# A change to a kernel

A Trainium2 kernel in raw Bass. Each change is traced through the code before it is run; then its result is given, and at the end why.

## The inputs

The reference program's inputs, by name, type and shape:

~~~text
x: float32 [4, 256, 256]
ctx_1024: float32 [4, 4096, 256]
L0_xattn_Wq: float32 [256, 256]
L0_xattn_bq: float32 [256]
L0_xattn_Wk: float32 [256, 256]
L0_xattn_bk: float32 [256]
L0_xattn_Wv: float32 [256, 256]
L0_xattn_bv: float32 [256]
L0_xattn_Wh: float32 [256, 256]
L0_xattn_bh: float32 [256]
L0_attn_Wqkv: float32 [256, 768]
L0_attn_bqkv: float32 [768]
L0_attn_Wout: float32 [256, 256]
L0_attn_bout: float32 [256]
L0_attn_omega: float32 [2, 16, 16, 32]
L0_attn_quad_nodes: float32 [2]
L0_attn_quad_weights: float32 [2]
L0_ffn_w_gate: int32 [768, 256]
L0_ffn_w_up: int32 [768, 256]
L0_ffn_w_down: int32 [256, 768]
~~~

## The kernel

This version passes the check below. Parts that the changes do not touch are left out, as marked.

~~~python
import concourse.bass as bass
from concourse import mybir
from contextlib import ExitStack
FP32 = mybir.dt.float32
FP32R = mybir.dt.float32r
BF16 = mybir.dt.bfloat16
INT32 = mybir.dt.int32
ALU = mybir.AluOpType
ACT = mybir.ActivationFunctionType
AX = mybir.AxisListType
B, S, D = 4, 256, 256
T = 4096
H = 16
DH = D // H
P = 128
CI = D // P
ST = S // P
CH = 512
NCH = T // CH
TT = CH // P
GH = 4
G = H // GH
STEPS = TT * G
PAIRS = TT // 2
QUAD = 2 * 2
M, R = 32, 2
F = R * M
HID = 768
HB = HID // P
EPS = 1e-5
ROOT_SEED, ROOT_STEPS = float(0x5F3759DF), 3
QUANT = 1.0 / 127.0
# ... lines 33 to 35 left out
HALF = H // CI
ROWS = P // 2
# ... lines 38 to 45 left out
DEN_LEAST, DEN_MOST = 2.0 ** -40, 2.0 ** 40
# ... lines 47 to 51 left out
SETUP_STEP = 5 * STEPS
UNITS = {0: ("k", 0, 0), 1: ("k", 0, 1), 4: ("k", 1, 0), 5: ("k", 1, 1),
         8: ("v", 0, 0), 10: ("v", 1, 0), 12: ("v", 2, 0), 13: ("v", 3, 0)}
VECTOR_ONLY = ("ln0", "kbd0", "kbd1", "qcopy", "qcopy0", "fullmax", "o", "ss0", "ss1", "norm0", "norm1",
               *(f"gate{k}" for k in range(HB)))
HEAD = ["ln0", "ln0T", "q", "kbd0", "max0", "max1", "kbd1", "max2", "max3", "maxT"]
# ... lines 58 to 74 stand in the diff
WIDE_QUADS = {AT[n] // QUAD for n in WIDE}
ACT_BEHIND = {n: 1 - AT[n] % 2 if AT[n] // QUAD in WIDE_QUADS else QUAD - 1 - AT[n] % QUAD for n in FEATS + GATES}
NEEDS = {"maxT": "max3", "oT0": "o", "oT1": "o", "qk1": "ln1T", "v": "ln1T", "qkT0": "norm0", "qkT1": "norm1",
         **{n: "qkT1" for n in FEATS}, **{f"A{p}": "qkT1" for p in range(H // 2)},
         **{f"pv{g}": f"A{2 * g + 1}" for g in range(G)}, "o2T0": "pv3", "o2T1": "pv3",
         **{f"gu{k}": f"gate{k - 2}" if k >= 2 else "ln2T" for k in range(HB)},
         **{f"max{n}": f"kbd{n // 2}" for n in range(4)}}
class Signals(dict):
# ... lines 83 to 93 left out
    def __init__(self, sem, prefix, head):
        for name in self.NAMES:
            self[name] = sem(prefix + name)
        self["k_stacked"] = [sem(prefix + "k_stacked0"), sem(prefix + "k_stacked1")]
# ... lines 98 to 103 left out
    def at(self, kind, clock, name):
        heads, tails, is_tail = clock
# ... lines 106 to 114 left out
    def ready(self, clock, name, banks):
        stages, products = self.stages["operand"][clock[2]], self.stages["product"][clock[2]]
        i, k = stages.index(name), products.index(name)
        need = NEEDS.get(name)
        i = stages.index(need) if need in stages else i - 1
        if k >= banks:
            i = max(i, stages.index(products[k - banks]))
        return self.at("operand", clock, stages[i])
class Interleaved(Signals):
    def __init__(self, sem, prefix):
        super().__init__(sem, prefix, HEAD)
# ... lines 126 to 132 stand in the diff
            self.rank[kind] = {s: i + 1 for i, s in enumerate(members)}
    def at(self, kind, clock, name):
        return self.rank[kind][(clock[1] if clock[2] else clock[0], name)]
    def ready(self, clock, name, banks):
        batch = clock[1] if clock[2] else clock[0]
        mine = TAIL if clock[2] else HEAD
        need = NEEDS.get(name) or mine[mine.index(name) - 1]
        least = self.rank["operand"][(batch, need)]
        products = [s for s in self.order if s in self.rank["product"]]
# ... lines 142 to 147 left out
BS = NCH * STEPS
STACKED = 16 * SLOTS
Q_STACKED = 16 * SLOTS
def stages_of(b, step):
    tails = [(b - 1, n) for n in TAIL if b and AT[n] == step]
    heads = [(b + 1, n) for n in HEAD if b + 1 < B and HEAD_AT[n] == step]
    return tails + heads
def perceiver(nc, x, ctxT, wqT, bq, wkT, bk, wvT, bv, whT, bh, wqkv, bqkv, wout, bout,
              omega, nodes, weights, wgT, wuT, wdT, out):
    ctx = ExitStack()
    with ctx:
        def sb(name, shape, dt=FP32):
            return ctx.enter_context(nc.sbuf_tensor(name, shape, dt))
        def sem(name):
            return ctx.enter_context(nc.semaphore(name))
# ... lines 163 to 166 left out
        oscr = scratch("oscr", [H, S, DH], FP32)
        wk = [sb("wk_hi", [P, CI, D], FP32R), sb("wk_lo", [P, CI, D], FP32R)]
        wv = [sb("wv_hi", [P, CI, D], FP32R), sb("wv_lo", [P, CI, D], FP32R)]
        wq_sb, wh_sb, wout_sb = sb("wq_sb", [P, CI, D]), sb("wh_sb", [P, CI, D]), sb("wout_sb", [P, CI, D])
        wqkv_sb = sb("wqkv_sb", [P, CI, 3 * D])
        wg_r, wu_r, wd_sb = sb("wg", [P, CI, HID], FP32R), sb("wu", [P, CI, HID], FP32R), sb("wd_sb", [P, HB, D])
        om_sb = sb("om_sb", [P, CI, P])
# ... lines 174 to 177 left out
        bh_sb, bout_sb = sb("bh_sb", [P, D]), sb("bout_sb", [P, D])
        bqkv_sb = sb("bqkv_sb", [P, 3 * D])
        node, weight = sb("node", [P, 1]), sb("weight", [P, 1])
        node_neg, clip_most, clip_least = sb("node_neg", [P, 1]), sb("clip_most", [P, 1]), sb("clip_least", [P, 1])
        node_amp = sb("node_amp", [P, R])
        feat_weight = sb("feat_weight", [P, 1])
        head_mask = sb("head_mask", [P, H // 2])
        half_power, root_power = sb("half_power", [P, ST]), sb("root_power", [P, R])
        ident = sb("ident", [P, P])
        ident_heads = sb("ident_heads", [P, DH, HALF])[:, :, :]
        causal = sb("causal", [P, 3 * P])
# ... lines 189 to 202 left out
        den_in = sb("den_in", [P, 2, H])
        den_ok = sb("den_ok", [P, 2])
        verdict, verdict_int = sb("verdict", [1, 1]), sb("verdict_int", [1, 1], INT32)
        xs, xn = sb("xs", [P, ST, D]), sb("xn", [P, ST, D])
        xh, xhT = sb("xh", [P, ST, D]), sb("xhT", [P, CI, S])
        xT = sb("xT", [P, CI, S])
        stats, mv = sb("stats", [P, ST, 6]), sb("mv", [P, ST, 2])
        veps, rstd = sb("veps", [P, ST]), sb("rstd", [P, ST])
        rden = sb("rden", [P, H])
        y = sb("y", [P, ST, D])
        chunk_max = y[:, 0, :].rearrange("p (t h c) -> p t h c", t=ST, c=NCH)
        qk = sb("qk", [P, ST, 2 * D])
        o_sb = qk[:, :, :].rearrange("p t (g s) -> p (t g) s", s=S)
        v1 = sb("v1", [P, ST, H, DH + 1])
        ss, rnorm = sb("ss", [P, ST, 2 * H]), sb("rnorm", [P, ST, 2 * H])
        qkT = sb("qkT", [P, 4, S])
        feat = sb("feat", [P, 2, 2, 2, S])
        kfeat = sb("kfeat", [P, 2, 2, S])
        amat = sb("amat", [P, GH, 3 * P])
# ... lines 222 to 226 left out
        hid = flat_amat.rearrange("p (k s) -> p k s", s=S)
        x_parts = [sb("x_hi", [P, CI, S], FP32R)[:, :, :], sb("x_lo", [P, CI, S], FP32R)[:, :, :]]
        gate_e, up = kfeat[:, 0, :, :], kfeat[:, 1, :, :]
        wstage = feat_flat
        wq_rows = kfeat_flat[:, 0:CI * D]
        ps_s = [ctx.enter_context(nc.psum_tensor(f"ps_s{i}", [P, 1024], FP32)) for i in range(2)]
        ps_o = ctx.enter_context(nc.psum_tensor("ps_o", [P, 1024], FP32))
        ps_pa = ctx.enter_context(nc.psum_tensor("ps_pa", [P, 1024], FP32))
        ps_p, ps_a = ps_pa[:, 0:512], ps_pa[:, 512:1024]
        wk_in, wq_in, wv_in, b_in, late_in, om_in, i_in, w_ready = (
            sem(n) for n in ("wk_in", "wq_in", "wv_in", "b_in", "late_in", "om_in", "i_in", "w_ready"))
        b_turned, bv_in, wq_turned = sem("b_turned"), sem("bv_in"), sem("wq_turned")
        setup_dve, setup_pool, setup_pow = sem("setup_dve"), sem("setup_pool"), sem("setup_pow")
        hot_made, hot_rows, hot_in = sem("hot_made"), sem("hot_rows"), sem("hot_in")
# ... lines 241 to 246 stand in the diff
            with eng.Fori(0, NCH // 2 - 1) as c:
                body(c * 2 + (p0 + 1), 1, c + p0 // 2, False, False)
                body(c * 2 + (p0 + 2), 0, c + (p0 // 2 + 1), False, False)
            body(p0 + NCH - 1, 1, p0 // 2 + NCH // 2 - 1, False, True)
        def bank_of(c, name, clock, alone):
            if not alone or name == "down":
                return ps_pa[:, :] if name in WIDE else ps_a
            if alone == "head":
# ... lines 255 to 266 left out
        def tail_of(b):
            return (b + 2, b, True)
# ... lines 269 to 279 left out
        def _(sp):
# ... lines 281 to 296 left out
            def write_key_half(c, q, par, j):
                wait_all((c["k_out"], q * 2 + (j + (2 if c is general else 1))))
                sp.dma_start(kscr[par][:, j, :, :].rearrange("i p t -> p i t"),
                             kparts[:, :, j, :].bitcast(FP32)).then_inc(c["k_written"], 16)
# ... lines 301 to 335 left out
            def write_output(c, clock):
                wait_all((c["operand"], c.at("operand", clock, "oT1")))
                for t in range(ST):
                    sp.dma_start(oscr[:, t * P:(t + 1) * P, :].rearrange("h s d -> s h d"),
                                 y[:, t, :].rearrange("p (h d) -> p h d", h=H)).then_inc(c["o_written"], 16)
            def regroup_output(c, tails):
                wait_all((c["o_written"], tails * 32 + 32))
                sp.dma_start(y[:, :, :], oscr.rearrange("(t a) (u s) d -> (a u) t (s d)", t=ST, u=S // DH)
                             ).then_inc(c["o_in"], 16)
            def store(c, clock, b):
                b = address(b)
                wait_all((c["operand"], c.at("operand", clock, "down")))
                sp.dma_start(out[bass.ds(b, 1), :, :].rearrange("b (i p) d -> p (b i) d", p=P),
                             y[:, :, :]).then_inc(c["stored"], 16)
            sp.dma_start(wstage[:, 0:CI * D].rearrange("p (i n) -> p i n", i=CI), wr(wkT)).then_inc(wk_in, 16)
            load_ctx(fast, NCH, 0)
            load_head(fast, 0)
            sp.dma_start(b_rows[:, 0:CI], bq).then_inc(b_in, 16)
            sp.dma_start(b_rows[:, CI:2 * CI], bk).then_inc(b_in, 16)
            sp.dma_start(wq_rows.rearrange("p (i n) -> p i n", i=CI), wr(wqT)).then_inc(wq_in, 16)
            sp.dma_start(wstage[:, CI * D:2 * CI * D].rearrange("p (i n) -> p i n", i=CI), wr(wvT)).then_inc(wv_in, 16)
# ... lines 357 to 360 left out
            sp.wait_ge(hot_rows, 1)
# ... lines 362 to 369 left out
            sp.wait_ge(hot_in, 16)
# ... lines 371 to 373 left out
            for b in range(B):
                for p in range(NCH):
# ... lines 376 to 378 left out
                    if p == 0 and b:
                        load_x(fast, b - 1,
                               *([(fast["operand"], fast.at("operand", tail_of(b - 2), "down"))] if b > 1 else []))
                        write_output(fast, tail_of(b - 1))
                        regroup_output(fast, b - 1)
                    if q + 3 < B * NCH:
# ... lines 385 to 406 stand in the diff
                c = general
                sp.sem_inc(c["stored"], 16)
                load_ctx(c, 2 * NCH, 0)
                load_ctx(c, 2 * NCH, 1)
                write_keys(c, 0, 0)
                stack_keys(c, 0, 0)
                with sp.Fori(0, B) as b:
                    load_head(c, b, (c["stored"], b * 16 + 16))
# ... lines 415 to 439 left out
                sp.wait_ge(c["stored"], B * 16 + 16)
                sp.wait_ge(c["k_stacked"][0], (B * NCH + 1) * STACKED)
# ... lines 442 to 444 left out
        def _(pe):
            mm = nc.tensor.matmul
            unit_out, wide_out = [None], [0]
            def project(c, unit, q, par, bank=ps_p):
                kind, j, part = unit
# ... lines 450 to 520 left out
            def stage(c, name, clock, alone):
# ... lines 522 to 568 left out
                elif kind == "feat":
                    for i in range(2):
                        for e in range(2):
                            at, pair = e * 512 + i * S, 2 * n + e
                            rows32 = slice(pair % 4 * 32, pair % 4 * 32 + 32)
                            last = mm(bank[:, at:at + S], om_sb[rows32, pair // 4, :], qkT[rows32, 2 * i + pair // 4, :],
                                      start=True, stop=True, skip_group_check=True)
                elif kind == "A":
                    f = n // 2
                    pe.wait_ge(c["kfeat"], c.at("kfeat", clock, f"feat{f}"))
                    for first, at in ((0, 0), (P, S)):
                        for e in range(2):
                            rows64 = slice(e * ROWS, (e + 1) * ROWS)
# ... lines 582 to 598 left out
                last.then_inc(c["product"], 1)
            def down_part(c, k, bank, clock=None):
                if clock is not None:
                    pe.wait_ge(c["operand"], c.at("operand", clock, f"gate{k}"))
                for t in range(ST):
                    last = mm(bank[:, t * D:(t + 1) * D], hid[:, k, t * P:(t + 1) * P], wd_sb[:, k, :],
                              start=k + t == 0, stop=k == HB - 1, skip_group_check=True)
                return last
            def warm(bank, count):
                for _ in range(count):
# ... lines 609 to 616 stand in the diff
                        stage(c, name, clock, alone)
            def value_product(c, n, s, par, starts, stops, vtile):
                i, g = s // G, s % G
                pe.wait_ge(c["exp_done"], n + (3 if c is general else 1))
                if c is general and g == 0:
                    pe.wait_ge(c["v_ready"], vtile + 2)
                elif c is fast and s % (STEPS // PAIRS) == 0:
# ... lines 624 to 630 left out
                last.then_inc(c["pv_done"], 1)
            def score(c, s, par, queries):
                i, g = s // G, s % G
                for j in (0, 2, 1, 3):
                    half, u = divmod(head_of_step(g, j), HALF)
                    rows = slice(half * ROWS, (half + 1) * ROWS)
# ... lines 637 to 639 left out
            def attend_pass(c, batch, q, n0, vt, stacked, par, first, last_chunk, next_values):
                pe.wait_ge(c["k_stacked"][par], stacked * STACKED + STACKED)
                for s in range(STEPS):
                    pe.wait_ge(c["exp_done"], n0 + (s + 1))
                    if first and s == 0:
                        pe.wait_ge(c["q_ready"], batch * G + G)
# ... lines 646 to 700 left out
            for b in range(B):
                for p in range(NCH):
# ... lines 703 to 712 left out
                    for s in range(0, STEPS, QUAD):
# ... lines 714 to 721 left out
                        else:
                            for t in (0, 1):
                                fast_scores(b, q, s + t)
                            values_up_to(n)
                            for t in (2, 3):
                                fast_scores(b, q, s + t)
# ... lines 728 to 738 stand in the diff
                c = general
                pe.sem_inc(c["pv_done"], NPROB)
                for unit in UNITS.values():
                    if unit[0] == "k":
                        project_free(c, unit, 0, 0)
                        project(c, unit, 0, 0)
                with pe.Fori(0, B) as b:
                    products(c, ["ln0T", "q"], head_general(b))
                    def maximum_pass(p, par, half, first, last_chunk):
# ... lines 748 to 751 left out
                        for s in range(STEPS):
                            t, hp = s // (H // 2), s % (H // 2)
                            pe.wait_ge(c["mreduced"], n0 + (s + 1))
                            for j in range(2):
                                h = 2 * hp + j
                                half, u = divmod(h, HALF)
                                rows = slice(half * ROWS, (half + 1) * ROWS)
# ... lines 759 to 774 left out
        def _(pool):
# ... lines 776 to 804 left out
            pool.dma_start(wqkv_sb[:, :, :], wr(wqkv)).then_inc(late_in, 16)
            for h in range(H):
                row, col = (h % 8) * DH, (h % 2) * F
                pool.dma_start(om_sb[row:row + DH, h // 8, col:col + F],
                             omega[h * DH:(h + 1) * DH, :]).then_inc(om_in, 16)
# ... lines 810 to 815 left out
            pool.dma_start(wd_sb[:, :, :].bitcast(INT32), wr(wdT)).then_inc(i_in, 16)
            def weighted(c, f, clock):
                pool.wait_ge(c["acted"], c.at("acted", clock, f"feat{f}"))
                pool.tensor_tensor(kfeat[:, f % 2, :, :], feat[:, f % 2, :, 1, :],
                                   feat_weight[:, :].unsqueeze(2).to_broadcast([P, 2, S]), ALU.mult
                                   ).then_inc(c["kfeat"], 1)
            def stage(c, name, clock):
                if name in FEATS:
                    weighted(c, FEATS.index(name), clock)
                elif name in ("ln0", "wh", "wout"):
                    power(c, name, clock)
            pool.wait_ge(setup_pow, 1)
            pool.tensor_tensor(node_amp[:, :], node_amp[:, :], root_power[:, :], ALU.pow).then_inc(setup_pow, 1)
            for b in range(B):
# ... lines 830 to 837 stand in the diff
                with pool.Fori(0, B) as b:
                    power(general, "ln0", head_general(b))
                    for name in TAIL:
                        stage(general, name, tail_general(b))
        @block.scalar
        def _(act):
            def probabilities(c, n, s):
                act.wait_ge(c["scores"], n + 1)
                act.wait_ge(c["pv_done"], n + 1)
                nc.scalar.activation(probs[s % NPROB][:, :], ps_s[s % 2][:, :], ACT.Exp,
                                     scale=float(DH) ** -0.5).then_inc(c["exp_done"], 1)
            def stage(c, name, clock, alone=False):
                if name in FEATS:
                    every = feat[:, FEATS.index(name) % 2, :, :, :].rearrange("p b c s -> p (b c s)")
                    act.wait_ge(c["operand"], c.at("operand", clock, name))
                    nc.scalar.activation(every, every, ACT.Exp, bias=node_neg[:, :]).then_inc(c["acted"], 1)
                else:
                    k = GATES.index(name)
                    act.wait_ge(c["product"], c.at("product", clock, name))
                    bank = bank_of(c, name, clock, alone)
                    nc.scalar.activation(gate_e[:, k % 2, :], bank[:, 0:S], ACT.Tanh, scale=QUANT / 2)
                    nc.scalar.activation(up[:, k % 2, :], bank[:, S:2 * S], ACT.Copy).then_inc(c["acted"], 1)
# ... lines 860 to 864 left out
            nc.scalar.activation(kstack[1][0:CI * SHIFT, :, :], one_hot[0:CI * SHIFT, :].unsqueeze(2)
                                 .to_broadcast([CI * SHIFT, HALF, CH]), ACT.Copy).then_inc(hot_rows, 1)
            act.wait_ge(wq_in, 16)
            nc.scalar.activation(by_heads(wq_sb), by_dims(wq_rows), ACT.Copy).then_inc(wq_turned, 1)
            for n in range(B * BS):
                act.wait_ge(fast["scores"], n + 1)
                if n >= AHEAD:
                    act.wait_ge(fast["pv_done"], n - AHEAD + 1)
                nc.scalar.activation(probs[n % AHEAD][:, :], ps_s[n % 2][:, :], ACT.Exp,
                                     scale=float(DH) ** -0.5).then_inc(fast["exp_done"], 1)
# ... lines 875 to 882 stand in the diff
                act.sem_inc(general["exp_done"], 2)
                with act.Fori(0, B) as b:
                    loop_of_steps(general, b)
                    for name in FEATS + GATES:
                        stage(general, name, tail_general(b), True)
        @block.vector
        def _(dve):
            v = nc.vector
            def cut(hi, lo, src):
                v.tensor_copy(hi, src)
                dve.drain()
                return v.tensor_tensor(lo, src, hi.bitcast(FP32), ALU.subtract)
            def split_ctx(c, q, par):
                dve.wait_ge(c["ctx_in"], q * 16 + 16)
                cut(ctx_hi[par][:, :, :], ctx_lo[par][:, :, :], ctx_raw[:, :, :]).then_inc(c["ctx_split"], 1)
            def keys_out(c, q, j, bank=ps_p):
# ... lines 899 to 901 left out
                bias = bk_sb[:, j:j + 1]
                v.tensor_scalar(kparts[:, 0, j, :], bank[:, :], bias, None, ALU.add)
                dve.drain()
                v.scalar_tensor_tensor(kparts[:, 1, j, :], bank[:, :], bias, kparts[:, 0, j, :].bitcast(FP32),
                                       ALU.add, ALU.subtract).then_inc(c["k_out"], 1)
            def values_out(c, vt, tile, par, steps_before):
                dve.wait_ge(c["v_proj"], vt + (tile + 1))
                if tile == 0 and steps_before is not None:
                    dve.wait_ge(c["pv_done"], steps_before + NPROB)
                v.tensor_tensor(values[par][:, tile, :, 0:DH],
                                ps_p[:, 0:D].rearrange("p (h d) -> p h d", h=H),
                                bv_sb[:, :].rearrange("p (h d) -> p h d", h=H), ALU.add).then_inc(c["v_ready"], 1)
            def fast_values_out(q, pair):
                dve.wait_ge(fast["v_proj"], q * PAIRS + pair + 1)
                if pair == 0 and q >= 2:
                    dve.wait_ge(fast["pv_done"], (q - 1) * STEPS)
# ... lines 918 to 934 left out
            def inverse_root(r, a, t):
                v.tensor_scalar(r.bitcast(INT32), a.bitcast(INT32), -0.5, ROOT_SEED, ALU.mult, ALU.add)
                for _ in range(ROOT_STEPS):
                    dve.drain()
                    v.scalar_tensor_tensor(t, a, -0.5, r, ALU.mult, ALU.mult)
                    dve.drain()
                    v.tensor_tensor(t, t, r, ALU.mult)
                    dve.drain()
                    last = v.scalar_tensor_tensor(r, t, 1.5, r, ALU.add, ALU.mult)
                return last
# ... lines 945 to 981 left out
                    v.tensor_tensor(xs[:, :, :], xs[:, :, :], (bh_sb if name == "wh" else bout_sb)[:, :].unsqueeze(1)
                                    .to_broadcast([P, ST, D]), ALU.add)
# ... lines 984 to 1134 left out
            def setup_tail():
# ... lines 1136 to 1142 left out
                dve.wait_ge(om_in, 16 * H)
# ... lines 1144 to 1151 left out
                dve.drain()
                dve.sem_inc(w_ready, 1)
            def fast_slot(b, p, s):
# ... lines 1155 to 1167 left out
                    keys_out(fast, q + 2, KEY_SLOTS[s], keys_bank(q + 2, KEY_SLOTS[s]))
                for name, clock in stages_at(b, p * STEPS + s):
                    stage(fast, name, clock)
                if s == SPLIT_SLOT and q + 3 < B * NCH:
                    split_ctx(fast, q + 3, 1 - p % 2)
            for b in range(B):
# ... lines 1174 to 1189 stand in the diff
                c = general
                v.memset(ps_o[:, :], 0.0)
                dve.drain()
                dve.sem_inc(c["k_out"], 1)
                dve.sem_inc(c["v_ready"], 1)
                dve.sem_inc(c["mreduced"], 2)
# ... lines 1196 to 1199 left out
                with dve.Fori(0, B) as b:
                    for name in ("ln0", "ln0T", "q", "qcopy0"):
                        stage(c, name, head_general(b))
                    def maximum_pass(p, par, half, first, last_chunk):
                        q, n0 = b * (2 * NCH) + p, b * BS + p * STEPS
                        for s in range(STEPS):
# ... lines 1206 to 1210 left out
                            if s in UNITS:
                                kind, j, part = UNITS[s]
# ... lines 1213 to 1218 left out
                    dve.drain()
# ... lines 1220 to 1256 left out
~~~

## The check

Each version is built for the chip and then run in the instruction-level simulator with its race detector on. The run must end, and the outputs must be finite and agree with the reference within bounds. A version can fail by a data race, a semaphore race, a deadlock, NaN or inf, wrong values, a read of memory that it has not written, or a refusal by the build. The simulator fills memory that was never written with NaN and refuses most reads of bytes that still belong to an earlier tile.

## Change 1, to the kernel above

~~~diff
--- before.py
+++ after.py
@@ -58,17 +58,25 @@
 HEAD_FIRST = ["ln0", "ln0T", "q", "kbd0", "kbd1", "max0", "max1", "max2", "max3", "maxT"]
 HEAD_GENERAL = ["ln0", "ln0T", "q", "qcopy0", "fullmax", "maxT", "qcopy"]
 AT = {"o": 1, "oT0": 3, "oT1": 4, "yT": 12, "wh": 13, "ln1T": 19, "qk0": 20, "ss0": 20, "qk1": 22, "ss1": 22, "v": 24,
-      "norm0": 26, "qkT0": 26, "norm1": 27, "qkT1": 28,
-      "feat0": 32, "feat1": 38, "A0": 42, "A1": 46, "feat2": 48, "pv0": 50, "A2": 54, "A3": 58, "pv1": 60, "feat3": 62,
-      "A4": 64, "A5": 70, "pv2": 72, "A6": 74, "A7": 78, "pv3": 80, "o2T0": 84, "o2T1": 86, "y2T": 88, "wout": 90,
-      "ln2T": 94, "gu0": 96, "gate0": 98, "gu1": 100, "gate1": 101, "gu2": 102, "gate2": 103, "gu3": 104, "gate3": 105,
-      "gu4": 106, "gate4": 107, "gu5": 110, "gate5": 111, "down": 122}
+      "norm0": 26, "norm1": 27, "qkT0": 28, "qkT1": 30,
+      "feat0": 38, "feat1": 42, "A0": 46, "A1": 48, "pv0": 52, "feat2": 54, "A2": 58, "A3": 62, "feat3": 64, "pv1": 66,
+      "A4": 70, "A5": 74, "pv2": 76, "A6": 78, "A7": 80, "pv3": 84, "o2T0": 86, "o2T1": 88, "y2T": 90, "wout": 92,
+      "ln2T": 96, "gu0": 99, "gate0": 101, "gu1": 102, "gate1": 103, "gu2": 104, "gate2": 105, "gu3": 106, "gate3": 107,
+      "gu4": 110, "gate4": 111, "gu5": 120, "gate5": 121, "down": 124}
 TAIL = list(AT)
-HEAD_AT = {"ln0": 86, "ln0T": 92, "q": 99, "kbd0": 106, "max0": 108, "kbd1": 110, "max1": 112, "max2": 115,
+HEAD_AT = {"ln0": 86, "ln0T": 94, "q": 100, "kbd0": 106, "max0": 108, "kbd1": 110, "max1": 112, "max2": 115,
            "max3": 116, "maxT": 118}
-WARM = {"yT": 30, "ln1T": 14, "qkT0": 22, "A0": 14, "y2T": 3, "ln2T": 12, "gu0": 3, "down": 5}
-WARM_JUDGED = 12
-NORMALISED = TAIL.index("oT1") + 1
+LAST_PRODUCTS = ["oT0", "oT1", "yT0", "yT1", "wh0", "wh1", "ln1T0", "ln1T1", "qk0", "qk1", "v", "qkT0", "qkT1",
+                 "feat0", "feat1", "A0", "A1", "feat2", "pv0", "A2", "A3", "feat3", "pv1", "A4", "A5", "pv2", "A6", "A7", "pv3",
+                 "o2T0", "o2T1", "y2T0", "y2T1", "wout0", "wout1", "ln2T", "gu0", "gu1", "gu2", "gu3", "gu4", "gu5",
+                 "down0", "down1"]
+LAST_VECTOR = ["o0", "y0", "y1", "yT0", "var1", "xn1_0", "xn1_1", "ln1T0", "qk0", "qk1", "norm0", "norm1", "qkT0",
+               "feat0", "feat1", "v", "A0", "A1", "feat2", "A2", "A3", "feat3", "A4", "A5", "A6", "A7", "o2T0", "o2T1", "y2T0",
+               "var2", "xn2_0", "xn2_1", "ln2T", *(f"{n}{k}" for k in range(HB) for n in ("gu", "gate")), "out0", "out1"]
+LAST_SCALAR = ["o1", "yT1", "ln1T1", "square0", "square1", "qkT1", "feat0", "feat1", "A0", "A1", "pv0", "feat2", "A2", "A3",
+               "pv1", "feat3", "A4", "A5", "pv2", "A6", "A7", "pv3", "y2T1", *(f"gu{k}" for k in range(HB))]
+LAST_POOL = ["var1", "feat0", "feat1", "feat2", "feat3", "var2"]
+LAST_BANKS = [n for g in range(G) for n in (f"A{2 * g}", f"A{2 * g + 1}", f"pv{g}")]
 FEATS = [f"feat{f}" for f in range(G)]
 WIDE = FEATS + [f"A{p}" for p in range(H // 2)]
 GATES = [f"gu{k}" for k in range(HB)]
@@ -126,7 +134,6 @@
         self.order = [(0, n) for n in HEAD_FIRST]
         for b in range(B):
             self.order += [(tail, n) for step in range(BS) for tail, n in stages_of(b, step)]
-        self.order += [(B - 1, n) for n in TAIL]
         self.rank = {}
         for kind, (per_head, per_tail) in self.stages.items():
             members = [s for s in self.order if s[1] in per_head or s[1] in per_tail]
@@ -241,6 +248,23 @@
         judged = sem("judged")
         fast = Interleaved(sem, "f_")
         general = Signals(sem, "g_", HEAD_GENERAL)
+        last_product, last_vector, last_scalar, last_pool, o_in_last = (
+            sem(n) for n in ("l_product", "l_vector", "l_scalar", "l_pool", "o_in_last"))
+        def product_of(name):
+            return last_product, LAST_PRODUCTS.index(name) + 1
+        def vector_of(name):
+            return last_vector, LAST_VECTOR.index(name) + 1
+        def scalar_of(name):
+            return last_scalar, LAST_SCALAR.index(name) + 1
+        def pool_of(name):
+            return last_pool, LAST_POOL.index(name) + 1
+        halves = [ps[:, k * 512:(k + 1) * 512] for ps in (ps_s[0], ps_s[1], ps_o) for k in range(2)]
+        def last_wide(name):
+            if name in FEATS:
+                return ps_s[FEATS.index(name) % 2]
+            return (ps_o, ps_pa)[LAST_BANKS.index(name) % 2]
+        def last_gate_bank(k):
+            return halves[(0, 1, 4, 5)[k % 4]]
         block = ctx.enter_context(nc.Block())
         def looped_passes(eng, body, p0=0):
             body(p0, 0, p0 // 2, True, False)
@@ -385,22 +409,30 @@
                         load_ctx(fast, NCH, q + 3)
                     if p == 1 and b + 1 < B:
                         load_head(fast, b + 1, (fast["product"], fast.at("product", head_of(b), "ln0T")))
-                    if q + 2 < B * NCH:
-                        write_key_half(fast, q + 2, p % 2, 0)
                     if b + 1 < B and p == HEAD_AT["q"] // STEPS:
                         write_queries(fast, head_of(b + 1))
                         stack_queries(fast, b + 1, qstacks[(b + 1) % 2])
                     if b + 1 < B and p == HEAD_AT["maxT"] // STEPS:
                         shift_queries(fast, head_of(b + 1), qstacks[(b + 1) % 2])
                     if q + 2 < B * NCH:
+                        write_key_half(fast, q + 2, p % 2, 0)
+                    if q + 2 < B * NCH:
                         write_key_half(fast, q + 2, p % 2, 1)
                     if b and p == AT["down"] // STEPS:
                         store(fast, tail_of(b - 1), b - 1)
             load_x(fast, B - 1, (fast["operand"], fast.at("operand", tail_of(B - 2), "down")))
-            write_output(fast, tail_of(B - 1))
-            regroup_output(fast, B - 1)
-            store(fast, tail_of(B - 1), B - 1)
-            sp.wait_ge(fast["stored"], B * 16)
+            for t in range(ST):
+                sp.wait_ge(*vector_of(f"y{t}"))
+                sp.dma_start(oscr[:, t * P:(t + 1) * P, :].rearrange("h s d -> s h d"),
+                             y[:, t, :].rearrange("p (h d) -> p h d", h=H)).then_inc(fast["o_written"], 16)
+            sp.wait_ge(fast["o_written"], B * 32)
+            for t, landed in enumerate((fast["o_in"], o_in_last)):
+                sp.dma_start(y[:, t, :], oscr[t * HALF:(t + 1) * HALF, :, :].rearrange("a (u s) d -> (a u) (s d)", u=S // DH)
+                             ).then_inc(landed, 16)
+            for t in range(ST):
+                sp.wait_ge(*vector_of(f"out{t}"))
+                sp.dma_start(out[B - 1, t * P:(t + 1) * P, :], y[:, t, :]).then_inc(fast["stored"], 16)
+            sp.wait_ge(fast["stored"], (B + 1) * 16)
             sp.sem_inc(fast["landed"], 1)
             sp.wait_ge(judged, 3)
             with sp.If(sp.value_load(verdict_int[0:1, 0:1]) < 1):
@@ -609,8 +641,6 @@
                     mm(bank[:, 0:P], ident[:, :], ident[:, :], start=True, stop=True)
             def products(c, names, clock, alone=False):
                 for name in names:
-                    if alone and c is fast:
-                        warm(ps_p, WARM.get(name, 0))
                     if alone and name[:4] == "gate" and name != "gate0":
                         down_part(c, int(name[4:]) - 1, ps_a, clock)
                     if name not in VECTOR_ONLY:
@@ -728,11 +758,140 @@
                             for t in range(QUAD):
                                 fast_slot(b, p, s + t)
             values_up_to(B * BS)
-            products(fast, TAIL[:NORMALISED], tail_of(B - 1), True)
-            warm(ps_p, WARM_JUDGED)
+            def turn_rows(bank, t, rows):
+                for i in range(CI):
+                    last = nc.tensor.transpose(bank[:, i * P:(i + 1) * P], rows[:, t, i * P:(i + 1) * P], ident[:, :])
+                return last
+            def rows_by(bank, t, w, n, col=0):
+                for k in range(CI):
+                    last = mm(bank[:, 0:n], xT[:, k, t * P:(t + 1) * P], w[:, k, col:col + n], start=k == 0, stop=k == CI - 1)
+                return last
+            def last_features(f):
+                bank = last_wide(f"feat{f}")
+                for i in range(2):
+                    for e in range(2):
+                        at, pair = e * 512 + i * S, 2 * f + e
+                        rows32 = slice(pair % 4 * 32, pair % 4 * 32 + 32)
+                        last = mm(bank[:, at:at + S], om_sb[rows32, pair // 4, :], qkT[rows32, 2 * i + pair // 4, :],
+                                  start=True, stop=True, skip_group_check=True)
+                last.then_inc(last_product, 1)
+            def last_pairs(n):
+                f, bank = n // 2, last_wide(f"A{n}")
+                for first, at in ((0, 0), (P, S)):
+                    for e in range(2):
+                        rows64 = slice(e * ROWS, (e + 1) * ROWS)
+                        last = mm(bank[:, e * 512 + at:e * 512 + at + S - first], kfeat[rows64, f % 2, n % 2, first:first + P],
+                                  feat[rows64, f % 2, n % 2, 0, first:S], start=True, stop=True, skip_group_check=True)
+                last.then_inc(last_product, 1)
+            def last_values(g):
+                pe.wait_ge(*vector_of(f"A{2 * g + 1}"))
+                pe.wait_ge(*scalar_of(f"A{2 * g + 1}"))
+                bank = last_wide(f"pv{g}")
+                for j in range(GH):
+                    mm(bank[32 * j:32 * j + DH + 1, 0:S], v1[:, 0, g * GH + j, :], amat[:, j, 0:S],
+                       start=True, stop=False, skip_group_check=True)
+                    last = mm(bank[32 * j:32 * j + DH + 1, P:S], v1[:, 1, g * GH + j, :], amat[:, j, S:S + P],
+                              start=False, stop=True, skip_group_check=True)
+                last.then_inc(last_product, 1)
+            def last_gates(k):
+                if k >= 4:
+                    pe.wait_ge(*vector_of(f"gu{k - 4}"))
+                bank = last_gate_bank(k)
+                for i, w in enumerate((wg_r, wu_r)):
+                    for n in range(CI):
+                        for part in range(2):
+                            last = mm(bank[:, i * S:(i + 1) * S], w[:, n, k * P:(k + 1) * P],
+                                      x_parts[part][:, n, :], start=n + part == 0, stop=n + part == CI)
+                last.then_inc(last_product, 1)
+            def last_down(k):
+                pe.wait_ge(*vector_of(f"gate{k}"))
+                for t in range(ST):
+                    last = mm(ps_a[:, t * D:(t + 1) * D], hid[:, k, t * P:(t + 1) * P], wd_sb[:, k, :],
+                              start=k + t == 0, stop=k == HB - 1, skip_group_check=True)
+                    if k == HB - 1:
+                        last.then_inc(last_product, 1)
+            for t in range(ST):
+                pe.wait_ge(*(scalar_of("o1") if t else vector_of("o0")))
+                for g in range(G):
+                    last = nc.tensor.transpose(halves[t][:, g * P:(g + 1) * P], o_sb[:, g, t * P:(t + 1) * P], ident[:, :])
+                last.then_inc(last_product, 1)
+            warm(ps_p, 12)
             pe.wait_ge(judged, 1)
             nc.tensor.transpose(ps_a[0:1, 0:P], den_ok[:, 0:1], ident[:, :]).then_inc(judged, 1)
-            products(fast, TAIL[NORMALISED:], tail_of(B - 1), True)
+            warm(ps_p, 26)
+            pe.wait_ge(fast["o_in"], B * 16)
+            turn_rows(halves[2], 0, y).then_inc(last_product, 1)
+            pe.wait_ge(o_in_last, 16)
+            turn_rows(halves[3], 1, y).then_inc(last_product, 1)
+            for t in range(ST):
+                pe.wait_ge(*(scalar_of("yT1") if t else vector_of("yT0")))
+                rows_by(halves[4 + t], t, wh_sb, D).then_inc(last_product, 1)
+            warm(ps_p, 7)
+            for t in range(ST):
+                pe.wait_ge(*vector_of(f"xn1_{t}"))
+                turn_rows(halves[2 + t], t, xn).then_inc(last_product, 1)
+            for t in range(ST):
+                pe.wait_ge(*(scalar_of("ln1T1") if t else vector_of("ln1T0")))
+                rows_by(halves[t], t, wqkv_sb, 2 * D).then_inc(last_product, 1)
+            for t in range(ST):
+                last = rows_by(ps_p[:, t * D:(t + 1) * D], t, wqkv_sb, D, 2 * D)
+            last.then_inc(last_product, 1)
+            warm(ps_o, 14)
+            for t in range(ST):
+                pe.wait_ge(*vector_of(f"norm{t}"))
+                for i in range(4):
+                    last = nc.tensor.transpose(halves[2 + t][:, i * P:(i + 1) * P], qk[:, t, i * P:(i + 1) * P], ident[:, :])
+                last.then_inc(last_product, 1)
+            pe.wait_ge(*vector_of("qkT0"))
+            pe.wait_ge(*scalar_of("qkT1"))
+            for f in range(2):
+                last_features(f)
+            warm(ps_o, 10)
+            pe.wait_ge(*vector_of("v"))
+            for g in range(G):
+                pe.wait_ge(*pool_of(f"feat{g}"))
+                if g:
+                    pe.wait_ge(*vector_of(f"A{2 * g - 2 + (g % 2)}"))
+                    pe.wait_ge(*scalar_of(f"A{2 * g - 2 + (g % 2)}"))
+                last_pairs(2 * g)
+                if g:
+                    pe.wait_ge(*scalar_of(f"pv{g - 1}"))
+                last_pairs(2 * g + 1)
+                if g + 2 < G:
+                    pe.wait_ge(*vector_of(f"feat{g}"))
+                    last_features(g + 2)
+                if g == G - 1:
+                    for t in range(ST):
+                        for k in range(G - 1):
+                            nc.tensor.transpose(halves[t][:, k * P:(k + 1) * P], o_sb[:, k, t * P:(t + 1) * P], ident[:, :])
+                last_values(g)
+            pe.wait_ge(*scalar_of(f"pv{G - 1}"))
+            for t in range(ST):
+                k = G - 1
+                nc.tensor.transpose(halves[t][:, k * P:(k + 1) * P], o_sb[:, k, t * P:(t + 1) * P], ident[:, :]
+                                    ).then_inc(last_product, 1)
+            warm(ps_p, 3)
+            for t in range(ST):
+                pe.wait_ge(*vector_of(f"o2T{t}"))
+                turn_rows(halves[2 + t], t, y).then_inc(last_product, 1)
+            for t in range(ST):
+                pe.wait_ge(*(scalar_of("y2T1") if t else vector_of("y2T0")))
+                rows_by(halves[4 + t], t, wout_sb, D).then_inc(last_product, 1)
+            warm(ps_p, 7)
+            for t in range(ST):
+                pe.wait_ge(*vector_of(f"xn2_{t}"))
+                for i in range(CI):
+                    last = nc.tensor.transpose(halves[2][:, i * S + t * P:i * S + (t + 1) * P], xn[:, t, i * P:(i + 1) * P],
+                                               ident[:, :])
+            last.then_inc(last_product, 1)
+            warm(ps_p, 4)
+            pe.wait_ge(*vector_of("ln2T"))
+            for k in range(HB):
+                last_gates(k)
+                if k >= 2:
+                    last_down(k - 2)
+            for k in (HB - 2, HB - 1):
+                last_down(k)
             pe.wait_ge(judged, 3)
             with pe.If(pe.value_load(verdict_int[0:1, 0:1]) < 1):
                 pe.wait_ge(fast["landed"], 1)
@@ -830,8 +989,16 @@
                 for step in range(BS):
                     for name, clock in stages_at(b, step):
                         stage(fast, name, clock)
-            for name in TAIL:
-                stage(fast, name, tail_of(B - 1))
+            def last_power(name):
+                pool.wait_ge(*vector_of(name))
+                pool.tensor_tensor(rstd[:, :], veps[:, :], half_power[:, :], ALU.pow).then_inc(last_pool, 1)
+            last_power("var1")
+            for f in range(G):
+                pool.wait_ge(*scalar_of(f"feat{f}"))
+                pool.tensor_tensor(kfeat[:, f % 2, :, :], feat[:, f % 2, :, 1, :],
+                                   feat_weight[:, :].unsqueeze(2).to_broadcast([P, 2, S]), ALU.mult
+                                   ).then_inc(last_pool, 1)
+            last_power("var2")
             pool.wait_ge(judged, 3)
             with pool.If(pool.value_load(verdict_int[0:1, 0:1]) < 1):
                 pool.wait_ge(fast["landed"], 1)
@@ -875,8 +1042,49 @@
                 for name in FEATS + GATES:
                     if n >= BS and AT[name] + ACT_BEHIND[name] == n % BS:
                         stage(fast, name, tail_of(n // BS - 1))
-            for name in FEATS + GATES:
-                stage(fast, name, tail_of(B - 1), True)
+            def last_columns(name, product, bank):
+                act.wait_ge(*product_of(product))
+                nc.scalar.activation(xT[:, :, P:S], bank[:, 0:S].rearrange("p (i s) -> p i s", i=CI), ACT.Copy
+                                     ).then_inc(last_scalar, 1)
+            def last_corner(n):
+                act.wait_ge(*product_of(f"A{n}"))
+                bank = last_wide(f"A{n}")
+                nc.scalar.activation(amat[:, n % 2 * 2:n % 2 * 2 + 2, P:S],
+                                     bank[:, :].rearrange("p (e k) -> p e k", e=2)[:, :, P:S], ACT.Copy
+                                     ).then_inc(last_scalar, 1)
+            def last_exponential(f):
+                every = feat[:, f % 2, :, :, :].rearrange("p b c s -> p (b c s)")
+                act.wait_ge(*vector_of(f"feat{f}"))
+                nc.scalar.activation(every, every, ACT.Exp, bias=node_neg[:, :]).then_inc(last_scalar, 1)
+            act.wait_ge(fast["pv_done"], B * BS)
+            nc.scalar.activation(o_sb[:, :, P:S], ps_o[:, :].rearrange("p (g s) -> p g s", g=G)[:, :, P:S], ACT.Copy
+                                 ).then_inc(last_scalar, 1)
+            last_columns("yT1", "yT1", halves[3])
+            last_columns("ln1T1", "ln1T1", halves[3])
+            for t in range(ST):
+                act.wait_ge(*vector_of(f"qk{t}"))
+                nc.scalar.activation(feat[:, 0, t, :, :].rearrange("p c s -> p (c s)"), qk[:, t, :], ACT.Square
+                                     ).then_inc(last_scalar, 1)
+            act.wait_ge(*product_of("qkT1"))
+            nc.scalar.activation(qkT[:, :, P:S], halves[3].rearrange("p (i s) -> p i s", i=4), ACT.Copy
+                                 ).then_inc(last_scalar, 1)
+            for f in range(2):
+                last_exponential(f)
+            for g in range(G):
+                for n in (2 * g, 2 * g + 1):
+                    last_corner(n)
+                act.wait_ge(*product_of(f"pv{g}"))
+                nc.scalar.activation(o_sb[:, g, :], last_wide(f"pv{g}")[:, 0:S], ACT.Copy).then_inc(last_scalar, 1)
+                if g + 2 < G:
+                    last_exponential(g + 2)
+            last_columns("y2T1", "y2T1", halves[3])
+            for k in range(HB):
+                act.wait_ge(*product_of(f"gu{k}"))
+                if k >= 2:
+                    act.wait_ge(*vector_of(f"gate{k - 2}"))
+                bank = last_gate_bank(k)
+                nc.scalar.activation(gate_e[:, k % 2, :], bank[:, 0:S], ACT.Tanh, scale=QUANT / 2)
+                nc.scalar.activation(up[:, k % 2, :], bank[:, S:2 * S], ACT.Copy).then_inc(last_scalar, 1)
             act.wait_ge(judged, 3)
             with act.If(act.value_load(verdict_int[0:1, 0:1]) < 1):
                 act.wait_ge(fast["landed"], 1)
@@ -1174,16 +1382,134 @@
                 for p in range(NCH):
                     for s in range(STEPS):
                         fast_slot(b, p, s)
-            for name in TAIL[:NORMALISED]:
-                stage(fast, name, tail_of(B - 1), True)
-            dve.drain()
+            def heads_of(t):
+                return halves[t].rearrange("p (h c) -> p h c", c=32)
+            def last_checks(t):
+                heads = heads_of(t)
+                v.tensor_scalar(den_in[:, 0, :], heads[:, :, DH], DEN_LEAST, DEN_MOST, ALU.max, ALU.min)
+                dve.drain()
+                v.tensor_tensor(den_in[:, 1, :], den_in[:, 0, :], heads[:, :, DH], ALU.is_equal)
+                dve.drain()
+                v.tensor_reduce(den_ok[:, 1:2], den_in[:, 1, :], AX.X, ALU.min)
+                dve.drain()
+                v.tensor_tensor(den_ok[:, 0:1], den_ok[:, 0:1], den_ok[:, 1:2], ALU.min)
+                dve.drain()
+            def last_columns(product, bank):
+                dve.wait_ge(*product_of(product))
+                v.tensor_copy(xT[:, :, 0:P], bank[:, 0:S].rearrange("p (i s) -> p i s", i=CI)).then_inc(last_vector, 1)
+            def add_bias(bias):
+                v.tensor_tensor(xs[:, :, :], xs[:, :, :], bias[:, :].unsqueeze(1).to_broadcast([P, ST, D]), ALU.add)
+                dve.drain()
+            def last_norm(product, var):
+                for t in range(ST):
+                    dve.wait_ge(*product_of(f"{product}{t}"))
+                    v.tensor_tensor(xs[:, t, :], xs[:, t, :], halves[4 + t][:, 0:D], ALU.add)
+                    dve.drain()
+                    v.bn_stats(stats[:, t, :], xs[:, t, :])
+                dve.drain()
+                for t in range(ST):
+                    v.bn_aggr(mv[:, t, :], stats[:, t, :])
+                dve.drain()
+                v.tensor_scalar(veps[:, :], mv[:, :, 1], EPS, None, ALU.add).then_inc(last_vector, 1)
+                dve.wait_ge(*pool_of(var))
+                for t in range(ST):
+                    v.tensor_scalar(xn[:, t, :], xs[:, t, :], mv[:, t, 0:1], rstd[:, t:t + 1], ALU.subtract, ALU.mult
+                                    ).then_inc(last_vector, 1)
+            def last_clip(f):
+                dve.wait_ge(*product_of(f"feat{f}"))
+                v.tensor_scalar(feat[:, f % 2, :, :, :].rearrange("p b c s -> p (b c s)"), last_wide(f"feat{f}")[:, :],
+                                clip_most[:, :], clip_least[:, :], ALU.min, ALU.max).then_inc(last_vector, 1)
+            def last_masks(n):
+                dve.wait_ge(*product_of(f"A{n}"))
+                blocks = last_wide(f"A{n}")[:, :].rearrange("p (e b k) -> p e b k", e=2, k=P)
+                into = amat[:, n % 2 * 2:n % 2 * 2 + 2, :].rearrange("p e (b k) -> p e b k", k=P)
+                v.tensor_tensor(into[:, :, 0:3:2, :], blocks[:, :, 0:3:2, :],
+                                causal[:, 0:P].unsqueeze(1).unsqueeze(1).to_broadcast([P, 2, 2, P]), ALU.mult
+                                ).then_inc(last_vector, 1)
+            dve.wait_ge(fast["pv_done"], B * BS)
+            v.tensor_copy(o_sb[:, :, 0:P], ps_o[:, :].rearrange("p (g s) -> p g s", g=G)[:, :, 0:P]).then_inc(last_vector, 1)
+            dve.wait_ge(fast["stored"], (B - 1) * 16)
+            for t in range(ST):
+                dve.wait_ge(*product_of(f"oT{t}"))
+                v.reciprocal(rden[:, :], heads_of(t)[:, :, DH])
+                dve.drain()
+                by_half = halves[t].rearrange("p (g a e c) -> p a g e c", a=CI, e=CI, c=32)
+                scale = rden[:, :].rearrange("p (g a e) -> p a g e", a=CI, e=CI)
+                for a in range(CI):
+                    last = v.tensor_tensor(y[:, t, a * P:(a + 1) * P].rearrange("p (g e d) -> p g e d", e=CI, d=DH),
+                                           by_half[:, a, :, :, 0:DH],
+                                           scale[:, a, :, :].unsqueeze(3).to_broadcast([P, G, CI, DH]), ALU.mult)
+                last.then_inc(last_vector, 1)
+                dve.drain()
+            for t in range(ST):
+                last_checks(t)
             dve.sem_inc(judged, 1)
+            dve.wait_ge(fast["x_in"], B * 16)
+            add_bias(bh_sb)
             dve.wait_ge(judged, 2)
             v.tensor_reduce(verdict[:, :], ps_a[0:1, 0:P], AX.X, ALU.min)
             dve.drain()
             v.tensor_copy(verdict_int[:, :], verdict[:, :]).then_inc(judged, 1)
-            for name in TAIL[NORMALISED:]:
-                stage(fast, name, tail_of(B - 1), True)
+            last_columns("yT0", halves[2])
+            last_norm("wh", "var1")
+            last_columns("ln1T0", halves[2])
+            for t in range(ST):
+                dve.wait_ge(*product_of(f"qk{t}"))
+                v.tensor_tensor(qk[:, t, :], halves[t], bqkv_sb[:, 0:2 * D], ALU.add).then_inc(last_vector, 1)
+                if t == 0:
+                    add_bias(bout_sb)
+            for t in range(ST):
+                dve.wait_ge(*scalar_of(f"square{t}"))
+                v.tensor_reduce(ss[:, t, :], feat[:, 0, t, :, :].rearrange("p c s -> p (c s)").rearrange("p (h d) -> p h d", d=DH),
+                                AX.X, ALU.add)
+            every, roots = (a[:, :, :].rearrange("p t h -> p (t h)") for a in (ss, rnorm))
+            dve.drain()
+            v.tensor_scalar(every, every, 1e-24, None, ALU.max)
+            dve.drain()
+            inverse_root(roots, every, feat[:, 1, 0, 0, 0:ST * 2 * H])
+            dve.drain()
+            for t in range(ST):
+                qk3 = qk[:, t, :].rearrange("p (h d) -> p h d", d=DH)
+                v.tensor_tensor(qk3, qk3, rnorm[:, t, :].unsqueeze(2).to_broadcast([P, 2 * H, DH]), ALU.mult
+                                ).then_inc(last_vector, 1)
+            dve.wait_ge(*product_of("qkT0"))
+            v.tensor_copy(qkT[:, :, 0:P], halves[2].rearrange("p (i s) -> p i s", i=4)).then_inc(last_vector, 1)
+            for f in range(2):
+                last_clip(f)
+            dve.wait_ge(*product_of("v"))
+            v.tensor_tensor(v1[:, :, :, 0:DH], ps_p[:, :].rearrange("p (t h d) -> p t h d", t=ST, d=DH),
+                            bqkv_sb[:, 2 * D:3 * D].rearrange("p (h d) -> p h d", h=H).unsqueeze(1).to_broadcast([P, ST, H, DH]),
+                            ALU.add).then_inc(last_vector, 1)
+            for g in range(G):
+                for n in (2 * g, 2 * g + 1):
+                    last_masks(n)
+                if g + 2 < G:
+                    dve.wait_ge(*product_of(f"A{2 * g + 1}"))
+                    last_clip(g + 2)
+            for t in range(ST):
+                heads = heads_of(t)
+                dve.wait_ge(*product_of(f"o2T{t}"))
+                v.tensor_scalar(rden[:, :], heads[:, :, DH], 1e-6, None, ALU.max)
+                dve.drain()
+                v.reciprocal(rden[:, :], rden[:, :])
+                dve.drain()
+                v.tensor_tensor(y[:, t, :].rearrange("p (h d) -> p h d", d=DH), heads[:, :, 0:DH],
+                                rden[:, :].unsqueeze(2).to_broadcast([P, H, DH]), ALU.mult).then_inc(last_vector, 1)
+                dve.drain()
+            last_columns("y2T0", halves[2])
+            last_norm("wout", "var2")
+            dve.wait_ge(*product_of("ln2T"))
+            cut(x_parts[0], x_parts[1], halves[2].rearrange("p (i s) -> p i s", i=CI)).then_inc(last_vector, 1)
+            for k in range(HB):
+                dve.wait_ge(*scalar_of(f"gu{k}"))
+                v.tensor_tensor(hid[:, k, :], up[:, k % 2, :], last_gate_bank(k)[:, 0:S], ALU.mult).then_inc(last_vector, 1)
+                dve.drain()
+                v.scalar_tensor_tensor(hid[:, k, :], gate_e[:, k % 2, :], 1.0, hid[:, k, :], ALU.add, ALU.mult
+                                       ).then_inc(last_vector, 1)
+            for t in range(ST):
+                dve.wait_ge(*product_of(f"down{t}"))
+                v.scalar_tensor_tensor(y[:, t, :], ps_a[:, t * D:(t + 1) * D], QUANT ** 3 / 2, xs[:, t, :], ALU.mult, ALU.add
+                                       ).then_inc(last_vector, 1)
             dve.wait_ge(judged, 3)
             with dve.If(dve.value_load(verdict_int[0:1, 0:1]) < 1):
                 dve.wait_ge(fast["landed"], 1)
~~~

### Trace

**Step 1. Inventory.**
- AT and HEAD_AT get new step numbers. WARM and NORMALISED go; five LAST_ lists arrive.
- Interleaved.order loses the tail of batch B-1.
- New semaphores: l_product, l_vector, l_scalar, l_pool, o_in_last. `halves` gives six one-bank views of ps_s[0], ps_s[1] and ps_o.
- SP: the first key half is written after the query DMAs. The last tail uses per-t DMAs on oscr, y and out.
- PE: a hand-written last tail over halves, ps_o, ps_pa and ps_a.
- Pool: two pow operations and four kfeat products.
- ACT: the right columns, the corner of A, squares, exponentials, pv copies and gates.
- DVE: the left columns, checks, norms, masks, gates, and out per t.

**Step 2. Schedule.** Do the wide products still miss the key and value slots? The old residues mod 16 are 0, 6, 10, 14. The new ones are 38→6, 42→10, 46→14, 48→0, 54→6, 58→10, 62→14, 64→0, 70→6, 74→10, 78→14, 80→0, which is the same set. gu5 at 120 has ACT_BEHIND 3, so ACT serves it after score 123 while DVE waits at 120. The printed PE branch issues all four scores of a quad, and old gu1 had the same lag of three (100→103). The bodies of the slots are left out. No cycle is visible.

**Step 3. SP order.** At p=6 SP waits for "q" (step 100, slot 4), and at p=7 for maxT (118, slot 6), before the first key half. Those keys are for q+2, so the current and next passes do not need them. No printed wait closes a cycle.

**Step 4. Counts.** `o_written` reaches (B-1)*32+32 = 128 = B*32. `o_in` reaches 3*16+16 = 64 = B*16, with the other DMA on its own semaphore. `stored` gets three batch stores and two halves, 5*16 = (B+1)*16. Each full total is awaited. `judged` steps 1 (DVE), 2 (PE), 3 (DVE), in a chain.

**Step 5. Rank lists against increments.** PE: oT, yT, wh, ln1T, qk, v, qkT, feat0, feat1, then for g=0: A0, A1, feat2, pv0; g=1: A2, A3, feat3, pv1; g=2: A4, A5, pv2; g=3: A6, A7, pv3; then o2T, y2T, wout, ln2T, gu0..5, down0, down1. It equals LAST_PRODUCTS. ACT: g=0 gives A0, A1, pv0, feat2; the last gives A6, A7, pv3, y2T1, gu. Equal. DVE: v follows feat1, feat2 follows A1, gu and gate alternate, out0 and out1 close. Equal. Pool has var1, feat0..3, var2. Equal.

**Step 6. First copies.** DVE reads `ps_o[...][:, :, 0:P]` and ACT reads `[:, :, P:S]` after the same `pv_done`. With g=4 of 256 columns, both engines read both banks of ps_o, unordered. The bytes are disjoint and both are reads. The Trainium skill's PSUM page says even two reads by different engines on one bank and quadrant collide. The masks and last_corner do the same on A banks. A byte-level detector would be silent here. The question of bank rules stays open until step 10.

**Step 7. A and pv banks.** By index parity A0, pv0, A3, A4, pv2, A7 use ps_o; A1, A2, pv1, A5, A6, pv3 use ps_pa. A1 overwrites v's bank after `vector_of("v")`. A2 overwrites A1 after A1's vector and scalar counts. A3 follows scalar pv0. A4 reuses A3's bank, and last_values(1) has already waited for A3. A6 follows A5, and A7 follows scalar pv2. feat2 enters ps_s[0] after clip feat0. In kfeat, Pool's feat2 depends on ACT feat2, DVE clip and PE product feat2, issued after A1, so the old readers are finished. amat: A2's mask waits for product A2, and PE matmuls complete in program order after pv0.

**Step 8. Uninitialised rows.** pv writes 17 of each 32 rows and ACT copies 128. ps_o and ps_pa columns 0:S already hold full A blocks, so the rest is written and finite. The transposes of k 0..2 into halves 0 and 1 follow scalar pv2, and clip feat2 precedes vector A5. The head layout is 4*4 groups of 32, matching `heads_of`.

**Step 9. SBUF reuse.** y's softmax write waits for `stored` 48. Regroup follows the full o_written. xT left and right columns are rewritten only after the next transposes, which PE completes after the wh or qk products. The squares go to feat[:,0]; the root's scratch takes 64 of 256 columns in feat[:,1]; both are consumed before the clips, with drains. gate_e and up wait for gate{k-2}. Gate banks 0, 1, 4, 5: k=4 waits for vector gu0, which follows scalar gu0. x_parts, the ln2T bank (one increment after both t) and hid are ordered. The PSUM operands are engine reads of fp32, legal.

**Step 10. down.** last_down(5) runs
`last = mm(ps_a[:, t * D:(t + 1) * D], ...)` and `if k == HB - 1: last.then_inc(last_product, 1)` for each t. The t=0 matmul raises down0, and PE goes straight to t=1, writing ps_a columns 256..511 with no wait. DVE does `dve.wait_ge(*product_of(f"down{t}"))` and with t=0 reads ps_a columns 0..255. ps_a is 512 fp32 = 2048 bytes, one bank, and both touch all 128 partitions. Is there a line that holds either engine? PE's only wait in last_down is gate5, before t=0; DVE's wait is down0 alone. So a PE write and a DVE read share bank and quadrants unordered. Disjoint columns do not help under the skill's rule. The other per-t handoffs (wh, y2T, qkT, o2T) use separate banks.

**Step 11. Weighing.** Values, counts and deadlocks look sound. The shared-bank accesses of steps 6 and 10 have no ordering; the PE write beside the DVE read is the clearer conflict, and the split ACT/DVE reads of ps_o come earlier if reads count. The forecast is a PSUM bank conflict, with doubt about whether the detector works by bank or by bytes. If it works by bytes, the version would be expected to pass.

Verdict before the run: it fails with a data race (chance of passing: 42 in 100).

### Result

The version failed with a data race.

~~~text
PsumBankConflict: PSUM bank conflict (core 0): Activation READ(ps_o) and the earlier DVE READ(ps_o) both use PSUM bank 4, partitions 0-31, and nothing orders them: the earlier instruction is DVE instruction #654 and engine Activation is only synchronized with DVE instructions through #652.
Prior Instruction I-14408 : DVE TensorCopy wait:S[f_pv_done]>=512 out=[dt.float32@qk_set:[[1024, 128], [256, 4], [1, 128]]] in=[dt.float32@ps_o_set:[[1024, 128], [256, 4], [1, 128]]]  update:S[l_vector]++1
Current Instruction I-12573 : ACT Activation wait:S[f_pv_done]>=512 out=[dt.float32@qk_set+128:[[1024, 128], [256, 4], [1, 128]]] in=[dt.float32@ps_o_set+128:[[1024, 128], [256, 4], [1, 128]], 0, 1, 0] func=ActivationFunctionType.Copy  update:S[l_scalar]++1
~~~

## Trying a fix

Step 6 found it: bank 4 is the first half of `ps_o`; DVE #654 copies columns 0:P, Activation P:S, and Activation knows DVE only through #652. A wait on `o0` orders them. The masks with `last_corner`, and step 10's `down`, need the same care.

~~~diff
--- before.py
+++ after.py
@@ -807,6 +807,6 @@
                 pe.wait_ge(*vector_of(f"gate{k}"))
                 for t in range(ST):
-                    last = mm(ps_a[:, t * D:(t + 1) * D], hid[:, k, t * P:(t + 1) * P], wd_sb[:, k, :],
-                              start=k + t == 0, stop=k == HB - 1, skip_group_check=True)
+                    last = mm((ps_a, ps_p)[t][:, 0:D], hid[:, k, t * P:(t + 1) * P], wd_sb[:, k, :],
+                              start=k == 0, stop=k == HB - 1, skip_group_check=True)
                     if k == HB - 1:
                         last.then_inc(last_product, 1)
@@ -1049,4 +1049,5 @@
             def last_corner(n):
                 act.wait_ge(*product_of(f"A{n}"))
+                act.wait_ge(*vector_of(f"A{n}"))
                 bank = last_wide(f"A{n}")
                 nc.scalar.activation(amat[:, n % 2 * 2:n % 2 * 2 + 2, P:S],
@@ -1058,4 +1059,5 @@
                 nc.scalar.activation(every, every, ACT.Exp, bias=node_neg[:, :]).then_inc(last_scalar, 1)
             act.wait_ge(fast["pv_done"], B * BS)
+            act.wait_ge(*vector_of("o0"))
             nc.scalar.activation(o_sb[:, :, P:S], ps_o[:, :].rearrange("p (g s) -> p g s", g=G)[:, :, P:S], ACT.Copy
                                  ).then_inc(last_scalar, 1)
@@ -1509,5 +1511,5 @@
             for t in range(ST):
                 dve.wait_ge(*product_of(f"down{t}"))
-                v.scalar_tensor_tensor(y[:, t, :], ps_a[:, t * D:(t + 1) * D], QUANT ** 3 / 2, xs[:, t, :], ALU.mult, ALU.add
+                v.scalar_tensor_tensor(y[:, t, :], (ps_a, ps_p)[t][:, 0:D], QUANT ** 3 / 2, xs[:, t, :], ALU.mult, ALU.add
                                        ).then_inc(last_vector, 1)
             dve.wait_ge(judged, 3)
~~~

Activation now reads `ps_o` and each A bank after DVE. DVE's masks wait only for PE products and earlier DVE work, so the new waits should close no cycle. The two `down` halves get separate banks, each opened by its own start at k == 0; `ps_p` is free by then. No count changes. The main doubt is the interleaved schedule in left-out slot bodies, which the early stop never judged in full. Chance of passing: 80 in 100.

The patched version passed the check.

The pass confirms that the patched version has no unordered pair the check reports; it does not test the mask or `down` hunks alone, and it was not run on a chip. The patch cures the fault. It gives up the overlap of Activation's `ps_o` and corner reads with DVE's. The forecast's "never judged in full" is too strong: 512 is B*BS, so every value product of the interleaved schedule had already run.

## Why change 1 failed

The deciding rule goes by bank and quadrant: the Trainium skill's PSUM page counts reads against reads. Before the change `o` was in `VECTOR_ONLY`, the printed Activation stage served only `FEATS` and `GATES`, and DVE had no per-half `down` signal.

A chip would be harmed too if the reads overlap, and the common wait makes overlap likely: that page measured the collision error and mostly wrong data for ScalarE reads with VectorE reads.

The trace in hindsight. The verdict was right, and step 6 decided it: it found the pair, both banks and the single common wait. Step 11 ranked the pair in step 10 as "the clearer conflict", but allowed that the `ps_o` reads come earlier. The doubts in steps 6 and 11 about a byte-level detector are settled: the check goes by bank and counts reads.

The mask and `last_corner` pair of step 6 and the `down` pair of step 10 are likely faults that the message does not name. The patched version has neither: `last_corner` also waits for `vector_of(f"A{n}")`, and `down` uses `(ps_a, ps_p)[t]`. Steps 2 and 3 rested partly on left-out slot bodies.

To carry over. When a change lets two different engines access PSUM, work out the banks and quadrants that each access pattern covers. Wherever they share one, require that waits order the two accesses, directly or through other engines, even if both only read and the columns are disjoint.
